# A change to a kernel

A Trainium2 kernel in Tile for eight cores. Each change is traced through the code before it is run; then its result is given, and at the end why.

## The inputs

From the reference program:

~~~python
kernel_name = 'mk_decoder_postln_d1_seqx_r4_7e9924'
~~~

The reference program's inputs, by name, type and shape, before any split over the cores:

~~~text
x: bfloat16 [4, 1024, 256]
ctx_1024: bfloat16 [4, 77, 256]
L0_attn_w_q: bfloat16 [256, 256]
L0_attn_w_k: bfloat16 [256, 256]
L0_attn_w_v: bfloat16 [256, 256]
L0_attn_w_o: bfloat16 [256, 256]
L0_xattn_Wq: bfloat16 [256, 256]
L0_xattn_bq: bfloat16 [256]
L0_xattn_Wk: bfloat16 [256, 256]
L0_xattn_bk: bfloat16 [256]
L0_xattn_Wv: bfloat16 [256, 256]
L0_xattn_bv: bfloat16 [256]
L0_ffn_gate_w: bfloat16 [256, 8]
L0_ffn_gate_b: bfloat16 [8]
L0_ffn_w1: bfloat16 [8, 256, 1024]
L0_ffn_b1: bfloat16 [8, 1024]
L0_ffn_w2: bfloat16 [8, 1024, 256]
L0_ffn_b2: bfloat16 [8, 256]
~~~

## The kernel

This version passes the check below. Parts that the changes do not touch are left out, as marked.

~~~python
import concourse.bass as bass
import concourse.tile as tile
from concourse import mybir
from concourse.masks import make_identity
F32 = mybir.dt.float32
F16 = mybir.dt.float16
BF = mybir.dt.bfloat16
I32 = mybir.dt.int32
ACT = mybir.ActivationFunctionType
ALU = mybir.AluOpType
AX = mybir.AxisListType
ET = mybir.EngineType
# ... lines 13 to 15 left out
def kernel(tc, ins, outs):
    nc = tc.nc
    V, S, T, G = nc.vector, nc.scalar, nc.tensor, nc.gpsimd
    pid = nc.sync.partition_id()
    half = pid % 2
    cst = tc.alloc_tile_pool(name="cst", bufs=1)
    wk = tc.alloc_tile_pool(name="wk", bufs=2)
    ps = tc.alloc_tile_pool(name="ps", bufs=2, space=bass.MemoryType.PSUM)
    def sb(shape, dt, name, tag=None):
        return cst.tile(shape, dt, name=name, tag=tag or name)
    x = ins["x"]
    xs = sb([128, 8, 256], BF, "xs")
    raw = {}
    def ldw(key, nm, eng):
        raw[key] = sb([128, 2, 256], BF, "w_" + key)
        eng.dma_start(out=raw[key][:], in_=ins[nm][:, :].rearrange("(t p) d -> p t d", p=128))
    ldw("q", "L0_attn_w_q", nc.scalar)
    ldw("k", "L0_attn_w_k", nc.scalar)
    nc.sync.dma_start(out=xs[:, 0:4, :], in_=x[0, bass.ds(half * 512, 512), :].rearrange("(p t) d -> p t d", p=128))
    nc.sync.dma_start(out=xs[:, 4:8, :], in_=x[0, bass.ds(512 - half * 512, 512), :].rearrange("(p t) d -> p t d", p=128))
    ldw("v", "L0_attn_w_v", nc.sync)
    ldw("o", "L0_attn_w_o", nc.sync)
    ctx = sb([77, 256], BF, "ctx")
    nc.sync.dma_start(out=ctx[:], in_=ins["ctx_1024"][0])
    for nm in ("Wq", "Wk", "Wv"):
        ldw("c" + nm, "L0_xattn_" + nm, nc.sync)
    bq = sb([128, 2, 1], BF, "bq")
    bk = sb([128, 2, 1], BF, "bk")
    bv = sb([1, 256], BF, "bv")
    gw = sb([128, 2, 8], BF, "gw")
    gb = sb([1, 8], BF, "gb")
    b2 = sb([8, 256], BF, "b2")
    w1 = sb([128, 8, 2, 1024], BF, "w1")
    w2 = sb([128, 8, 8, 256], BF, "w2")
    b1z = sb([128, 1024], BF, "b1z")
    sel = sb([128, 8, 256], BF, "sel")
    with nc.allow_non_contiguous_dma(reason="small"):
        nc.sync.dma_start(out=bq[:], in_=ins["L0_xattn_bq"][:].rearrange("(t p o) -> p t o", p=128, o=1))
        nc.sync.dma_start(out=bk[:], in_=ins["L0_xattn_bk"][:].rearrange("(t p o) -> p t o", p=128, o=1))
    nc.sync.dma_start(out=bv[:], in_=ins["L0_xattn_bv"][:].rearrange("(o d) -> o d", o=1))
    nc.sync.dma_start(out=gw[:], in_=ins["L0_ffn_gate_w"][:, :].rearrange("(t p) e -> p t e", p=128))
# ... lines 57 to 92 stand in the diff
    def xt(c, pro=False):
        p = ps.tile([128, 2, 4, 2, 128], BF, name="tpx", tag="sc") if pro else None
        for dh in range(2):
            q = p[:, dh, :, 0] if pro else ms([128, 4, 128], BF, "tpx")[:]
            for t in range(4):
                T.transpose(q[:, t, :], xs[:, 4 * c + t, dh * 128:(dh + 1) * 128], idb[:])
            o = xT[:, dh, c * 512:(c + 1) * 512].rearrange("p (t f) -> p t f", t=4)
            if dh == 0 or not pro:
                V.tensor_copy(o, q)
            else:
                S.activation(o, q, ACT.Copy)
    def wt(key):
        p = ms([128, 2, 2, 128], BF, "tpw")
        for dh in range(2):
            for ot in range(2):
                T.transpose(p[:, dh, ot, :], raw[key][:, ot, dh * 128:(dh + 1) * 128], idb[:])
        if key == "q":
            S.activation(wT[key][:, :, :, 0:16], p[:].rearrange("p a o (h d) -> p a (o h) d", d=16), ACT.Copy)
        elif key == "k":
            V.tensor_copy(wT[key][:, :, :, 0:16], p[:].rearrange("p a o (h d) -> p a (o h) d", d=16))
        else:
            V.tensor_copy(wT[key][:], p[:].rearrange("p a o d -> p a (o d)"))
    ksum = sb([128, 4], F32, "ksum")
    def wg(nm, g, dh):
        return wT[nm][:, dh, 4 * g:4 * g + 4, :].rearrange("p h d -> p (h d)")
    def proj_k(g, c, act=False):
        kp = ps.tile([128, 512], F32, name="kp", tag="avB", bufs=1) if act else ms([128, 512], F32, "kp")
        for dh in range(2):
            T.matmul(kp[:], lhsT=wg("k", g, dh), rhs=xT[:, dh, c * 512:(c + 1) * 512], start=dh == 0, stop=dh == 1)
        if c == 0:
            V.tensor_reduce(ksum[:, g:g + 1], kp[:, 0:256], axis=AX.X, op=ALU.add, apply_absolute_value=True)
        if act:
            S.activation(KT[:, g, c * 512:(c + 1) * 512], kp[:], ACT.Identity, bias=one16[:])
        else:
            V.tensor_scalar(KT[:, g, c * 512:(c + 1) * 512], kp[:], one16[:], None, op0=ALU.add)
    qps = {}
    def proj_q1(g, act=False):
        qp = ps.tile([128, 512], F32, name="qp", tag="avA", bufs=1) if act else ms([128, 512], F32, "qp")
        for dh in range(2):
            T.matmul(qp[:], lhsT=wg("q", g, dh), rhs=xT[:, dh, 0:512], start=dh == 0, stop=False, skip_group_check=True)
        aq = wk.tile([128, 512], F16, name="aq")
# ... lines 134 to 142 stand in the diff
        bl = wk.tile([128, 128], F16, name="bl")
        V.tensor_scalar(bl[:], blk[:], ksum[:, g:g + 1], -2.0 / 256.0, op0=ALU.mult, op1=ALU.mult)
        T.matmul(qp[:], lhsT=bl[:], rhs=aq[:], start=False, stop=True, skip_group_check=True)
        if act:
            for cs in (slice(0, 256), slice(256, 512)):
                V.tensor_scalar(Qz[:, g, 0, cs], qp[:, cs], mk[:, 0:1], None, op0=ALU.mult)
                S.activation(Qz[:, g, 1, cs], qp[:, cs], ACT.Copy, scale=mk[:, 1:2])
        else:
# ... lines 151 to 157 stand in the diff
            for dh in range(2):
                T.matmul(vp[:, k2, :], lhsT=xT[:, dh, (kt + k2) * 128:(kt + k2 + 1) * 128], rhs=wT["v"][:, dh, :],
                         start=dh == 0, stop=dh == 1)
        V.tensor_copy(VA[:, kt:kt + 2, :, 0:16], vp[:].rearrange("p k (h d) -> p k h d", d=16))
    ctxT = sb([128, 2, 77], BF, "ctxT")
    bkf = sb([128, 2, 1], F32, "bkf")
    K2T = sb([128, 2, 77], F16, "K2T")
    V2 = sb([77, 256], F16, "V2")
    GT = sb([128, 2, 77], F16, "GT")
    gbr = sb([1, 77], F16, "gbr")
    idh = sb([128, 128], F16, "idh")
    iotaf = sb([128, 128], F32, "iotaf")
    iob = sb([128, 128], BF, "iob")
# ... lines 171 to 192 stand in the diff
                T.transpose(p[:, g, :], wo[:, ot, 4 * g:4 * g + 4, :].rearrange("p h d -> p (h d)"), idb[:])
            V.tensor_copy(woT[:, :, ot * 128:(ot + 1) * 128], p[:])
            yield
    def context():
        wt("cWq")
        p = ms([128, 2, 128], BF, "tpc")
        for dh in range(2):
            T.transpose(p[:, dh, 0:77], ctx[:, dh * 128:(dh + 1) * 128], idb[:77, :77])
        V.tensor_copy(ctxT[:], p[:, :, 0:77])
        yield
        p = ms([128, 2, 77], F32, "k2p")
        for oh in range(2):
            for dh in range(2):
                T.matmul(p[:, oh, :], lhsT=raw["cWk"][:, dh, oh * 128:(oh + 1) * 128], rhs=ctxT[:, dh, :],
                         start=dh == 0, stop=dh == 1)
        for oh in range(2):
            V.tensor_scalar(K2T[:, oh, :], p[:, oh, :], bkf[:, oh, :], None, op0=ALU.add)
        yield
        p = ms([77, 256], F32, "v2p")
        for dh in range(2):
            T.matmul(p[:], lhsT=ctxT[:, dh, :], rhs=raw["cWv"][:, dh, :], start=dh == 0, stop=False)
        T.matmul(p[:], lhsT=ones[:, :77], rhs=bv[:], start=False, stop=True)
        V.tensor_copy(V2[:], p[:])
        yield
        p = ms([128, 2, 77], F32, "gp")
        for dh in range(2):
            for oh in range(2):
                T.matmul(p[:, dh, :], lhsT=wT["cWq"][:, oh, dh * 128:(dh + 1) * 128], rhs=K2T[:, oh, :],
                         start=oh == 0, stop=oh == 1)
        V.tensor_copy(GT[:], p[:])
        p = ms([1, 77], F32, "gbp")
        for oh in range(2):
            T.matmul(p[:], lhsT=bq[:, oh, :], rhs=K2T[:, oh, :], start=oh == 0, stop=oh == 1)
        V.tensor_copy(gbr[:], p[:])
        yield
    CH = [(0, 256), (256, 128), (384, 128)]
    AO = sb([128, 4, 512], F16, "AO")
    RL = sb([128, 4, 16], F32, "RL")
# ... lines 231 to 242 stand in the diff
                for j in range(4):
                    for r in range(2):
                        T.matmul(av[r][32 * j:32 * j + 32, :], lhsT=VA[64 * r:64 * r + 64, kt, 4 * g + j, :],
                                 rhs=P[64 * r:64 * r + 64, j // 2, k, j % 2, :], start=kt == 0, stop=kt == 7,
# ... lines 247 to 254 stand in the diff
                V.reciprocal(rr, lb[:, 16::32])
                V.transpose(lb[:], rr.unsqueeze(2).broadcast_to([128, nq // 32, 32]))
                G.tensor_tensor(AO[:, g, q0:q0 + nq], s[:], lb[:], op=ALU.mult)
        for c, (q0, nq) in enumerate(CH):
            nk = 256 // nq
            for g in range(4):
                for i in range(8 // nk):
                    sc = ps.tile([128, 2, nk, 2, nq], F32, name="sc", tag="sc")
                    for k in range(nk):
                        kt = nk * i + k
                        for cc in range(4):
                            for r in range(2):
                                T.matmul(sc[32 * cc:32 * cc + 32, r, k],
                                         lhsT=KT[64 * r:64 * r + 64, g, kt * 128 + 32 * cc:kt * 128 + 32 * cc + 32],
                                         rhs=Qz[64 * r:64 * r + 64, g, :, q0:q0 + nq], start=True, stop=True,
                                         skip_group_check=True, tile_position=(64 * r, 32 * cc))
# ... lines 271 to 289 stand in the diff
            V.bn_stats(st[:], y3[:, t, :])
            V.bn_aggr(mv[:, t, :], st[:])
        ve = wk.tile([128, nt], F32, name="ve" + nm)
# ... lines 293 to 298 stand in the diff
        p = ms([128, 2, nt, 128], F16, "tpa")
        for dh in range(2):
            for t in range(nt):
                T.transpose(p[:, dh, t, :], src[:, t, dh * 128:(dh + 1) * 128], idh[:])
        V.tensor_copy(dst[:], p[:].rearrange("p a t f -> p a (t f)"))
    st = {}
    def chain(c):
# ... lines 306 to 312 stand in the diff
                T.matmul(p[:, t, :], lhsT=AO[:, g, q0 + t * 128:q0 + (t + 1) * 128], rhs=woT[:, g, :],
                         start=g == 0, stop=g == 3)
# ... lines 315 to 322 stand in the diff
        sp = ms([128, nt, 77], F32, "sp")
        for t in range(nt):
            for dh in range(2):
                T.matmul(sp[:, t, :], lhsT=x1T[:, dh, t * 128:(t + 1) * 128], rhs=GT[:, dh, :], start=dh == 0, stop=False)
            T.matmul(sp[:, t, :], lhsT=ones[:], rhs=gbr[:], start=False, stop=True)
        mx = wk.tile([128, nt], F32, name="mx")
        V.tensor_reduce(mx[:], sp[:], axis=AX.X, op=ALU.max)
        nm = wk.tile([128, nt], F32, name="nm")
        V.tensor_scalar_mul(nm[:], mx[:], -1.0 / 16.0)
        A = wk.tile([128, nt, 77], F16, name="A")
        sm = wk.tile([128, nt], F32, name="sm")
        for t in range(nt):
            S.activation(A[:, t, :], sp[:, t, :], ACT.Exp, bias=nm[:, t:t + 1], scale=1.0 / 16.0, accum_out=sm[:, t:t + 1])
        rc = wk.tile([128, nt], F32, name="rc")
        V.reciprocal(rc[:], sm[:])
        yield 0.13 * nt, 1.4 if fast[0] else 2.0
        p = ms([77, nt, 128], F16, "tA")
        for t in range(nt):
            T.transpose(p[:, t, :], A[:, t, :], idh[:])
        AT = wk.tile([77, nt, 128], F16, name="AT")
        V.tensor_copy(AT[:], p[:])
        yield 0.07 * nt, 0.8
        p = ms([128, nt, 256], F32, "xp")
        for t in range(nt):
            T.matmul(p[:, t, :], lhsT=AT[:, t, :], rhs=V2[:], start=True, stop=True)
        y2 = wk.tile([128, nt, 256], F32, name="y2", tag="y", bufs=1)
# ... lines 349 to 356 stand in the diff
        lp = ms([128, nt, 8], F32, "lp")
        for t in range(nt):
            for dh in range(2):
                T.matmul(lp[:, t, :], lhsT=x2T[:, dh, t * 128:(t + 1) * 128], rhs=gw[:, dh, :], start=dh == 0, stop=False)
            T.matmul(lp[:, t, :], lhsT=ones[:], rhs=gb[:], start=False, stop=True)
        lg = wk.tile([128, nt, 8], F32, name="lg")
        V.tensor_copy(lg[:], lp[:])
        m8 = wk.tile([128, nt, 8], F32, name="m8")
        for t in range(nt):
            V.max(m8[:, t, :], lg[:, t, :])
        mask = wk.tile([128, nt, 8], BF, name="mask")
        V.tensor_tensor(mask[:], lg[:], m8[:, :, 1:2].broadcast_to([128, nt, 8]), op=ALU.is_ge)
        yield 0.12 * nt, 1.1
        pc = ms([128, 2, nt, 8], F32, "pc")
        mf = mask[:].rearrange("p t e -> p (t e)")
        T.matmul(pc[:, 0].rearrange("p t e -> p (t e)"), lhsT=triu[:], rhs=mf, start=True, stop=True)
        T.matmul(pc[:, 1].rearrange("p t e -> p (t e)"), lhsT=onesb[:], rhs=mf, start=True, stop=True)
        cnt = wk.tile([1, 8], F32, name="cnt")
        V.tensor_reduce(cnt[:], pc[0:1, 1].rearrange("p t e -> p e t"), axis=AX.X, op=ALU.max)
        cnti = wk.tile([1, 8], I32, name="cnti")
        V.tensor_single_scalar(cnti[:], cnt[:], 1.0, op=ALU.max)
        pos = wk.tile([128, nt, 8], F32, name="pos")
# ... lines 379 to 397 stand in the diff
            cnti[0:1, 0:8], engines=(ET.PE, ET.DVE, ET.Activation), min_val=1, max_val=128,
            skip_runtime_bounds_check_because="counts of 128 tokens clamped to at least 1")
        def shapes(eng, mults):
            one = eng.to_reg(1)
            consts = {k: eng.to_reg(k) for k in sorted({m for m in mults if m > 1} | {128})}
            spec = [(regs[e], m) for e in range(8) for m in mults]
            handles = []
            for q in range(0, len(spec), 4):
                part = spec[q:q + 4]
                rg = [eng.shape_register(16 * (c % 2) + q + i) for i in range(len(part))]
                eng.move_shape(rg, [[(one, n), (consts[128], consts[m]) if m > 1 else (one, one), (one, one), (one, one)]
                                    for n, m in part])
                handles += rg
            return {(e, m): handles[len(mults) * e + i] for e in range(8) for i, m in enumerate(mults)}
# ... lines 412 to 429 stand in the diff
        def ev(e, on_act, m, out, in_, relu=False):
            if on_act and fast[0]:
                r = hS[e, m]
                S.activation(out.shape_from_register(r), in_.shape_from_register(r), ACT.Relu if relu else ACT.Copy)
            else:
                r = hV[e, m]
                o, i = out.shape_from_register(r), in_.shape_from_register(r)
                if relu:
                    V.tensor_scalar(o, i, 0.0, None, op0=ALU.max)
                else:
                    V.tensor_copy(o, i)
        def flat(a):
            return a.rearrange("p a t s -> p (a t) s")
        def gather(e):
            xg = ms([128, 2, nt, 128], F32, "xg")
            r1 = hT[e, 1]
            for dh in range(2):
                for t in range(nt):
                    T.matmul(xg[:, dh, t, :].shape_from_register(r1), lhsT=x2s[c][:, t, dh * 128:(dh + 1) * 128],
                             rhs=OH[:, t, e, :].shape_from_register(r1), start=True, stop=True)
            xgs[e] = wk.tile([128, 2, nt, 128], BF, name="xgs")
            ev(e, False, 2 * nt, flat(xgs[e][:]), flat(xg[:]))
        def up_bank(e, hw, f0, n):
            r2 = hT[e, nt]
            for f in range(n):
                fc = f0 + f
                for dh in range(2):
                    T.matmul(hw[:, f].shape_from_register(r2) if nt == 2 else hw[:, f, 0].shape_from_register(r2),
# ... lines 458 to 461 left out
                T.matmul(hw[:, f].shape_from_register(r2) if nt == 2 else hw[:, f, 0].shape_from_register(r2),
                         lhsT=b1z[:, fc * 128:(fc + 1) * 128],
                         rhs=(se if nt == 2 else se[:, 0]).shape_from_register(r2), start=False, stop=True)
        def up(e):
            hh[e] = wk.tile([128, 8, nt, 128], BF, name="h")
            if fast[0]:
                n = 2 * per
                for i in range(8 // n):
                    hw = ps.tile([128, n, nt, 128], F32, name="hw", tag="sc")
                    up_bank(e, hw, n * i, n)
                    ev(e, (e + i) % 2 == 1 if nt == 1 else i == 1, 8, flat(hh[e][:, n * i:n * i + n]), flat(hw[:]), True)
                    yield
            else:
                for i in range(8 // per):
                    hw = ms([128, per, nt, 128], F32, "hp")
                    up_bank(e, hw, per * i, per)
                    ev(e, False, 4, flat(hh[e][:, per * i:per * i + per]), flat(hw[:]), True)
                    if i % 2 == 1:
                        yield
        def down(e):
            r2 = hT[e, nt]
            yT = ms([128, 2, nt, 128], F32, "yT")
            for q in range(2):
                for dh in range(2):
                    for fc in range(4 * q, 4 * q + 4):
                        T.matmul((yT[:, dh] if nt == 2 else yT[:, dh, 0]).shape_from_register(r2),
                                 lhsT=w2[:, e, fc, dh * 128:(dh + 1) * 128],
                                 rhs=(hh[e][:, fc] if nt == 2 else hh[e][:, fc, 0]).shape_from_register(r2),
                                 start=q == 0 and dh == 0 and fc == 0, stop=q == 1 and fc == 7, skip_group_check=True)
# ... lines 491 to 498 stand in the diff
                for dh in range(2):
                    T.transpose(yp[:, t, dh * 128:(dh + 1) * 128], yts[e][:, dh, t, :], idb[:])
            if fast[0]:
                S.activation(ysb[:, e, 0:nt], yp[:], ACT.Copy)
            else:
                V.tensor_copy(ysb[:, e, 0:nt], yp[:])
            todo.append(e)
        def scatter(limit):
            if not acc:
                acc.append(ps.tile([128, nt, 256], F32, name="acc", tag="avA", bufs=1) if fast[0]
                           else ms([128, nt, 256], F32, "acc"))
                for t in range(nt):
                    T.matmul(acc[0][:, t, :], lhsT=c8s[:, t, :], rhs=b2[:], start=t == 0, stop=False, skip_group_check=True)
            for _ in range(min(limit, len(todo))):
                e = todo.pop(0)
                for t in range(nt):
# ... lines 515 to 598 stand in the diff
        t0 = CH[c][0] // 128
        every[c] = sb([128, 8, nt * 256], BF, "every%d" % c, "early" if c == 1 else None)
        with tc.collective(replica_groups=[list(range(8))], shared_outs=[every[c][:]], sems=1) as cc:
            (recv,) = cc.sems
            cc.remote_dma_broadcast_einops(every[c][:], res[c][:].rearrange("p t d -> p (t d)"), remote_sem=recv,
                                           repeat="R p f -> S p R f")
            cc.wait_inc(recv, 16, acquire=[every[c][:]])
        of = outs[0][:, :, :].rearrange("b (h p t) d -> p (b h) t d", p=128, h=2)
        for r in range(0, 8, 4):
# ... lines 608 to 654 stand in the diff
                break
            used = step()
            if used is None:
                now[0] = max(now[0], min(s[2] for s in eligible()))
            else:
                now[0] += used
        assert not live
    for p_ in (ps, wk, cst):
        p_.release()
~~~

## The check

Each version is built for the chip and then run in the instruction-level simulator with its race detector on. The run must end, and the outputs must be finite and agree with the reference within bounds. A version can fail by a data race, a semaphore race, a deadlock, NaN or inf, wrong values, a read of memory that it has not written, or a refusal by the build. The simulator fills memory that was never written with NaN and refuses most reads of bytes that still belong to an earlier tile. Tile gives a tile its slot at its first write; tiles of one tag take their slots in the order in which the code first writes them, while other ready work may be reordered; a deadlock over slots is found when the kernel is built.

## Change 1, to the kernel above

~~~diff
--- before.py
+++ after.py
@@ -57,36 +57,41 @@
     nc.sync.dma_start(out=gb[:], in_=ins["L0_ffn_gate_b"][:].rearrange("(o d) -> o d", o=1))
     nc.sync.dma_start(out=b2[:], in_=ins["L0_ffn_b2"][:, :])
     idb = sb([128, 128], BF, "idb")
-    make_identity(nc, idb[:])
     KT = sb([128, 4, 1024], F16, "KT")
     Qz = sb([128, 4, 2, 512], F16, "Qz")
     VA = sb([128, 8, 16, 32], F16, "VA")
-    G.memset(VA[:].rearrange("p a b c -> p (a b c)").bitcast(F32), 0.0)
-    G.memset(VA[:, :, :, 16:17], 1.0)
     mk = sb([128, 2], F32, "mk")
-    for a in range(2):
-        for r in range(4):
-            V.memset(mk[32 * r:32 * r + 32, a:a + 1], 1.0 if r % 2 == a else 0.0)
     wT = {}
     for nm in ("q", "k"):
         wT[nm] = sb([128, 2, 16, 32], BF, "wT_" + nm)
-        V.memset(wT[nm][:].rearrange("p a b c -> p (a b c)").bitcast(F32), 0.0)
     for nm in ("v", "cWq"):
         wT[nm] = sb([128, 2, 256], BF, "wT_" + nm)
     wo = sb([128, 2, 16, 32], BF, "wo")
     woT = sb([128, 4, 256], BF, "woT")
     blk = sb([128, 128], F32, "blk")
-    V.memset(blk[:], 0.0)
-    for j in range(4):
-        V.memset(blk[32 * j:32 * j + 32, 32 * j + 16:32 * j + 17], 1.0)
     ones = sb([1, 128], BF, "ones")
-    V.memset(ones[:], 1.0)
     one16 = sb([128, 1], F32, "one16")
-    V.tensor_reduce(one16[:], idb[:, 16:128:32], axis=AX.X, op=ALU.add)
     onesb = sb([128, 128], BF, "onesb")
-    V.memset(onesb[:], 1.0)
     mhalf = sb([128, 2], F32, "mhalf")
-    V.memset(mhalf[:], -0.5)
+    zer = sb([128, 256], BF, "zer")
+    def early_consts():
+        make_identity(nc, idb[:])
+        G.memset(VA[:].rearrange("p a b c -> p (a b c)"), 1.0)
+        V.memset(zer[:], 0.0)
+        for nm in ("q", "k"):
+            V.memset(wT[nm][:].rearrange("p a b c -> p (a b c)").bitcast(F32), 0.0)
+        for c in range(2):
+            for r in range(4):
+                V.memset(mk[32 * r:32 * r + 32, c:c + 1], 1.0 if r % 2 == c else 0.0)
+        V.memset(blk[:], 0.0)
+        for j in range(4):
+            V.memset(blk[32 * j:32 * j + 32, 32 * j + 16:32 * j + 17], 1.0)
+        V.memset(ones[:], 1.0)
+        V.memset(onesb[:], 1.0)
+        V.memset(mhalf[:], -0.5)
+        V.tensor_reduce(one16[:], idb[:, 16:128:32], axis=AX.X, op=ALU.add)
+    def warm(dst, n, start=False):
+        T.matmul(dst, lhsT=zer[:, 0:128], rhs=zer[:, 0:n], start=start, stop=True, skip_group_check=True)
     def ms(shape, dt, name):
         return ps.tile(shape, dt, name=name, tag="ms")
     xT = sb([128, 2, 1024], BF, "xT", "early")
@@ -134,9 +139,7 @@
         if act:
             S.activation(aq[:], qp[:], ACT.Abs)
         else:
-            V.tensor_copy(aq[:], qp[:])
-            aqi = aq[:].bitcast(mybir.dt.uint16)
-            V.tensor_single_scalar(aqi, aqi, 0x7FFF, op=ALU.bitwise_and)
+            V.tensor_single_scalar(aq[:], qp[:], 0.0, op=ALU.abs_max)
         qps[g] = qp, aq
     def proj_q2(g, act=False):
         qp, aq = qps.pop(g)
@@ -151,7 +154,7 @@
             qt = wk.tile([128, 512], F16, name="qt")
             V.tensor_copy(qt[:], qp[:])
             V.tensor_scalar(Qz[:, g, 0, :], qt[:], mk[:, 0:1], None, op0=ALU.mult)
-            V.tensor_scalar(Qz[:, g, 1, :], qt[:], mk[:, 1:2], None, op0=ALU.mult)
+            G.tensor_scalar(Qz[:, g, 1, :], qt[:], mk[:, 1:2], None, op0=ALU.mult)
     def proj_v(kt):
         vp = ms([128, 2, 256], F32, "vp")
         for k2 in range(2):
@@ -171,22 +174,22 @@
     pidx = sb([128, 1], F32, "pidx")
     triu = sb([128, 128], BF, "triu")
     yb = [sb([128, 512], BF, "yb%d" % i) for i in range(2)]
-    def late_consts():
-        V.tensor_copy(idh[:], idb[:])
+    def pool_consts():
         G.iota(iotaf[:], [[1, 128]], base=0, channel_multiplier=0, allow_small_or_imprecise_dtypes=True)
         G.iota(pidx[:], [[0, 1]], base=0, channel_multiplier=1, allow_small_or_imprecise_dtypes=True)
         G.tensor_copy(iob[:], iotaf[:])
-        V.tensor_scalar(triu[:], iotaf[:], pidx[:], None, op0=ALU.is_gt)
+        G.memset(wo[:].rearrange("p a b c -> p (a b c)").bitcast(F32), 0.0)
         G.memset(b1z[:], 0.0)
         nc.sync.dma_start(out=b1z[0:8, :], in_=ins["L0_ffn_b1"][:, :])
         for i in range(2):
             G.memset(yb[i][:], 0.0)
         G.tensor_copy(sel[:], idb[:, 0:8].unsqueeze(2).broadcast_to([128, 8, 256]))
+        G.tensor_copy(wo[:, :, :, 0:16], raw["o"][:].rearrange("p t (h d) -> p t h d", d=16))
         G.tensor_copy(bkf[:], bk[:])
+    def late_consts():
+        V.tensor_copy(idh[:], idb[:])
+        V.tensor_scalar(triu[:], iotaf[:], pidx[:], None, op0=ALU.is_gt)
     def out_weights():
-        G.memset(wo[:].rearrange("p a b c -> p (a b c)").bitcast(F32), 0.0)
-        G.tensor_copy(wo[:, :, :, 0:16], raw["o"][:].rearrange("p t (h d) -> p t h d", d=16))
-        yield
         for ot in range(2):
             p = ms([128, 4, 128], BF, "tpo")
             for g in range(4):
@@ -231,12 +234,14 @@
     def attention():
         pend = []
         cur = {}
+        count = 0
         def run_av(q):
             c, g, i, P = q
             q0, nq = CH[c]
             nk = 256 // nq
             if i == 0:
-                cur["av"] = [ps.tile([128, nq], F32, name="av%d" % r, tag="av" + "AB"[r], bufs=1) for r in range(2)]
+                cur["t"] = [ps.tile([128, 512], F32, name="av%d" % r, tag="av" + "AB"[r], bufs=1) for r in range(2)]
+                cur["av"] = [t[:, 0:nq] for t in cur["t"]]
             av = cur["av"]
             for k in range(nk):
                 kt = nk * i + k
@@ -247,8 +252,8 @@
                                  skip_group_check=True, tile_position=(64 * r, 32 * j))
             if kt == 7:
                 s = wk.tile([128, nq], F32, name="avs")
-                V.tensor_copy(s[:], av[0][:])
-                V.tensor_tensor(s[:], s[:], av[1][:], op=ALU.add)
+                V.tensor_copy(s[:], av[0])
+                V.tensor_tensor(s[:], s[:], av[1], op=ALU.add)
                 lb = wk.tile([128, nq], F32, name="avl")
                 V.transpose(lb[:], s[:])
                 rr = RL[:, g, q0 // 32:(q0 + nq) // 32]
@@ -271,19 +276,22 @@
                     P = wk.tile([128, 2, nk, 2, nq], BF, name="P", bufs=3)
                     S.activation(P[:], sc[:], ACT.Exp, scale=0.25)
                     pend.append((c, g, i, P))
+                    count += 1
+                    if count % 2:
+                        continue
                     ended = None
-                    if len(pend) > 2:
+                    while len(pend) > 2:
                         q = pend.pop(0)
                         run_av(q)
                         if q[1] == 3 and (q[2] + 1) * (256 // CH[q[0]][1]) == 8:
                             ended = q[0]
-                    yield ended
+                    yield ended, (lambda n: warm(cur["t"][0][:, 256:256 + n], n)) if "t" in cur else None
         for q in pend:
             run_av(q)
-        yield len(CH) - 1
+        yield len(CH) - 1, None
     x2s = [sb([128, n // 128, 256], F16, "x2s%d" % c) for c, (_, n) in enumerate(CH)]
     res = [sb([128, n // 128, 256], BF, "res%d" % c) for c, (_, n) in enumerate(CH)]
-    def norm(nt, y3, nm, dst):
+    def norm_a(nt, y3, nm):
         mv = wk.tile([128, nt, 2], F32, name="mv" + nm)
         for t in range(nt):
             st = wk.tile([128, 6], F32, name="st" + nm)
@@ -293,6 +301,9 @@
         V.tensor_scalar_add(ve[:], mv[:, :, 1], 1e-5)
         rs = wk.tile([128, nt], F32, name="rs" + nm)
         G.tensor_tensor(rs[:], ve[:], mhalf[:, 0:nt], op=ALU.pow)
+        return mv, rs
+    def norm_b(nt, y3, mr, dst):
+        mv, rs = mr
         for t in range(nt):
             V.tensor_scalar(dst[:, t, :], y3[:, t, :], mv[:, t, 0:1], rs[:, t:t + 1], op0=ALU.subtract, op1=ALU.mult)
     def transp(nt, src, dst):
@@ -306,7 +317,7 @@
         q0, nq = CH[c]
         nt = nq // 128
         t0 = q0 // 128
-        k = 0.55 + 0.225 * nt
+        l1 = 1.4 + 0.85 * nt
         p = ms([128, nt, 256], F32, "op")
         for t in range(nt):
             for g in range(4):
@@ -315,8 +326,10 @@
         y = wk.tile([128, nt, 256], F32, name="y", tag="y", bufs=1)
         V.tensor_tensor(y[:], p[:], xs[:, t0:t0 + nt, :], op=ALU.add)
         x1h = wk.tile([128, nt, 256], F16, name="x1h")
-        norm(nt, y, "1", x1h)
-        yield 0.25 * nt, 4.3 * k
+        mr = norm_a(nt, y, "1")
+        yield 0.27 * nt, l1
+        norm_b(nt, y, mr, x1h)
+        yield 0.0, 0.3 + 0.33 * nt
         x1T = wk.tile([128, 2, nq], F16, name="x1T")
         transp(nt, x1h, x1T)
         yield 0.15 * nt, 0.9
@@ -349,8 +362,10 @@
         for t in range(nt):
             V.scalar_tensor_tensor(y2[:, t, :], p[:, t, :], rc[:, t:t + 1], x1h[:, t, :], op0=ALU.mult, op1=ALU.add)
         x2h = x2s[c]
-        norm(nt, y2, "2", x2h)
-        yield 0.13 * nt, 4.3 * k
+        mr = norm_a(nt, y2, "2")
+        yield 0.13 * nt, l1
+        norm_b(nt, y2, mr, x2h)
+        yield 0.0, 0.3 + 0.33 * nt
         x2T = wk.tile([128, 2, nq], F16, name="x2T")
         transp(nt, x2h, x2T)
         yield 0.15 * nt, 0.9
@@ -379,19 +394,32 @@
         V.scalar_tensor_tensor(pos[:], pc[:, 0], 1.0, mask[:], op0=ALU.add, op1=ALU.mult)
         V.tensor_scalar_add(pos[:], pos[:], -1.0)
         OH = wk.tile([128, nt, 8, 128], BF, name="OH", tag="OH%d" % nt, bufs=3 - nt)
-        for e in range(8):
-            for t in range(nt):
-                V.tensor_scalar(OH[:, t, e, :], iob[:], pos[:, t, e:e + 1], None, op0=ALU.is_equal)
         lm = wk.tile([128, nt, 8], F32, name="lm")
         V.tensor_tensor(lm[:], lg[:], m8[:, :, 0:1].broadcast_to([128, nt, 8]), op=ALU.subtract)
         ex = wk.tile([128, nt, 8], F32, name="ex")
         S.activation(ex[:], lm[:], ACT.Exp)
-        st[c] = OH, cnti, mask, ex
-        yield 0.07, 0.5 + 1.3 * nt
+        for e in range(8):
+            for t in range(nt):
+                V.tensor_scalar(OH[:, t, e, :], iob[:], pos[:, t, e:e + 1], None, op0=ALU.is_equal)
+            if (e + 1) * nt % 4 == 0 and e < 7:
+                yield 0.07 if (e + 1) * nt == 4 else 0.0, 0.65
+        em = wk.tile([128, nt, 8], F32, name="em")
+        V.tensor_tensor(em[:], ex[:], mask[:], op=ALU.mult)
+        es = wk.tile([128, nt], F32, name="es")
+        V.tensor_reduce(es[:], em[:], axis=AX.X, op=ALU.add)
+        er = wk.tile([128, nt, 1], F32, name="er")
+        V.reciprocal(er[:, :, 0], es[:])
+        TW = wk.tile([128, nt, 8, 2], BF, name="TW")
+        G.tensor_copy(TW[:, :, :, 0], pidx[:].unsqueeze(2).broadcast_to([128, nt, 8]))
+        V.tensor_tensor(TW[:, :, :, 1], em[:], er[:].broadcast_to([128, nt, 8]), op=ALU.mult)
+        C8 = wk.tile([128, nt, 8], BF, name="C8")
+        V.tensor_copy(C8[:], TW[:, :, :, 1])
+        st[c] = OH, cnti, TW, C8
+        yield 0.0, 0.8
     fast = [False]
     ysb = sb([128, 8, 2, 256], BF, "ysb")
     def moe(c):
-        OH, cnti, mask, ex = st.pop(c)
+        OH, cnti, TW, C8 = st.pop(c)
         nt = CH[c][1] // 128
         per = 4 // nt
         _, regs = nc.values_load_multi_w_load_instructions(
@@ -412,18 +440,8 @@
         hT = shapes(T, sorted({1, nt}))
         hV = shapes(V, [2 * nt, 8] if nt == 2 or fast[0] else [2, 4])
         hS = shapes(S, [2 * nt, 8]) if nt == 2 or fast[0] else None
-        em = wk.tile([128, nt, 8], F32, name="em")
-        V.tensor_tensor(em[:], ex[:], mask[:], op=ALU.mult)
-        es = wk.tile([128, nt], F32, name="es")
-        V.tensor_reduce(es[:], em[:], axis=AX.X, op=ALU.add)
-        er = wk.tile([128, nt, 1], F32, name="er")
-        V.reciprocal(er[:, :, 0], es[:])
-        TW = wk.tile([128, nt, 8, 2], BF, name="TW")
-        V.tensor_tensor(TW[:, :, :, 1], em[:], er[:].broadcast_to([128, nt, 8]), op=ALU.mult)
-        G.tensor_copy(TW[:, :, :, 0], pidx[:].unsqueeze(2).broadcast_to([128, nt, 8]))
-        C8 = wk.tile([128, nt, 8], BF, name="C8")
-        V.tensor_copy(C8[:], TW[:, :, :, 1])
         tws = wk.tile([128, nt, 8, 2], F32, name="tws")
+        twe = wk.tile([128, 8, nt, 2], F32, name="twe")
         CT = wk.tile([128, nt, 8, 128], BF, name="CT", bufs=1)
         c8s = wk.tile([8, nt, 128], BF, name="c8s")
         xgs, hh, yts, acc, todo = {}, {}, {}, [], []
@@ -491,8 +509,9 @@
             yts[e] = yb[e % 2][:, 0:nt * 256].rearrange("p (a t s) -> p a t s", a=2, t=nt)
             ev(e, True, 2 * nt, flat(yts[e]), flat(yT[:]))
         def weights(e):
+            V.tensor_copy(twe[:, e], tws[:, :, e, :])
             for t in range(nt):
-                G.tensor_scalar(CT[:, t, e, :], iob[:], tws[:, t, e, 0:1], tws[:, t, e, 1:2], op0=ALU.is_equal, op1=ALU.mult)
+                G.tensor_scalar(CT[:, t, e, :], iob[:], twe[:, e, t, 0:1], twe[:, e, t, 1:2], op0=ALU.is_equal, op1=ALU.mult)
         def turn(e):
             yp = (ps.tile([128, nt, 256], BF, name="yp", tag="avB", bufs=1) if fast[0] else ms([128, nt, 256], BF, "yp"))
             for t in range(nt):
@@ -515,84 +534,62 @@
                     T.matmul(acc[0][:, t, :], lhsT=CT[:, t, e, :], rhs=ysb[:, e, t, :], start=False, stop=True,
                              skip_group_check=True)
         gather(0)
-        yield 0.1, 0.5
         tw = ms([128, nt, 8, 2], F32, "twp")
         for t in range(nt):
             for e in range(8):
                 T.matmul(tw[:, t, e, :], lhsT=OH[:, t, e, :], rhs=TW[:, t, e, :], start=True, stop=True)
         V.tensor_copy(tws[:], tw[:])
+        yield 0.3, 0.3
         p = ms([8, nt, 128], BF, "c8t")
         for t in range(nt):
             T.transpose(p[:, t, :], C8[:, t, :], idb[:])
         V.tensor_copy(c8s[:], p[:])
-        yield 0.25 * nt, 0.3
-        u = 0.3 + 0.12 * nt
-        for e in range(8):
-            for i, _ in enumerate(up(e)):
-                if i == 0:
-                    if e > 0:
-                        turn(e - 1)
-                    weights(e)
-                    if nt == 2:
-                        yield u, 0.1
+        u = 0.2 + 0.15 * nt
+        for e in range(10):
             if e < 7:
                 gather(e + 1)
-            if fast[0] and e > 0:
-                scatter(8)
-            yield u, 0.2
-            down(e)
-            yield u, 0.2
-        turn(7)
+            if e < 8:
+                weights(e)
+                for _ in up(e):
+                    yield u, 0.1
+            if 1 <= e < 9:
+                down(e - 1)
+            if 2 <= e:
+                turn(e - 2)
+            if fast[0] and e > 2:
+                scatter(len(todo) - 1)
+            yield u, 0.1
         while todo:
-            yield 0.3, 0.3
             scatter(2)
+            yield 0.2, 0.3
         y3 = wk.tile([128, nt, 256], F32, name="y3", tag="y", bufs=1)
         V.tensor_tensor(y3[:], acc[0][:], x2s[c][:], op=ALU.add)
-        norm(nt, y3, "3", res[c])
+        mr = norm_a(nt, y3, "3")
+        yield 0.0, l3[nt]
+        norm_b(nt, y3, mr, res[c])
+        yield 0.0, 0.0
         share(c)
+    l3 = {1: 1.9, 2: 2.8}
     def load_moe():
         for e in range(8):
             nc.sync.dma_start(out=w1[:, e], in_=ins["L0_ffn_w1"][e].rearrange("(t p) f -> p t f", p=128))
             nc.sync.dma_start(out=w2[:, e], in_=ins["L0_ffn_w2"][e].rearrange("(t p) d -> p t d", p=128))
     def side_a():
-        proj_v(0)
-        yield 0.3, 0.6
-        xt(1)
-        yield 0.3, 0.6
-        proj_k(0, 1)
-        yield 0.3, 0.6
-        proj_v(2)
-        yield 0.3, 0.6
-        proj_q1(1)
-        yield 0.3, 0.6
-        proj_v(4)
-        yield 0.3, 0.6
-        proj_k(1, 0)
-        yield 0.3, 0.6
-        proj_q2(1)
-        proj_v(6)
-        yield 0.3, 0.6
-        late_consts()
-        yield 0.0, 0.9
-        proj_k(1, 1)
-        yield 0.3, 0.6
         ow = out_weights()
-        for g in (2, 3):
-            proj_q1(g)
-            yield 0.3, 0.6
-            proj_k(g, 0)
-            yield 0.3, 0.6
-            proj_q2(g)
-            yield 0.3, 0.6
-            proj_k(g, 1)
-            yield 0.3, 1.9
-            next(ow, None)
-            next(ow, None)
-            yield 0.3, 1.0
-        for _ in ow:
-            yield 0.3, 0.6
-        for _ in context():
-            yield 0.3, 0.6
+        cx = context()
+        seq = [(lambda: proj_k(0, 1), 0.53), (lambda: proj_v(2), 0.53),
+               (lambda: proj_q1(1), 0.53), (lambda: proj_k(1, 0), 0.53),
+               (lambda: proj_v(4), 0.53), (lambda: proj_q2(1), 0.3),
+               (lambda: proj_v(6), 0.53), (lambda: proj_k(1, 1), 0.53)]
+        seq += [(lambda: proj_q1(2), 0.53), (late_consts, 0.0), (lambda: next(ow), 0.3),
+                (lambda: proj_k(2, 0), 0.53), (lambda: proj_q2(2), 0.3),
+                (lambda: proj_k(2, 1), 0.53), (lambda: next(ow), 0.3),
+                (lambda: proj_q1(3), 0.53), (lambda: next(cx), 0.4),
+                (lambda: proj_k(3, 0), 0.53), (lambda: proj_q2(3), 0.3),
+                (lambda: proj_k(3, 1), 0.53), (lambda: next(cx), 0.1), (lambda: next(cx), 0.3), (lambda: next(cx), 0.3)]
+        for f, c in seq:
+            f()
+            yield c, 0.0
     every = {}
     def share(c):
         nt = CH[c][1] // 128
@@ -608,47 +605,60 @@
             nc.sync.dma_start(out=of[:, r:r + 4, t0:t0 + nt, :],
                               in_=every[c][:, r:r + 4, :].rearrange("p r (t d) -> p r t d", t=nt))
     load_moe()
+    now = [0.0]
+    live = []
+    def start(key, gen, lag=0.0):
+        live.append([key, gen, now[0] + lag])
+        live.sort(key=lambda s: s[0])
+    def eligible():
+        moes = [s for s in live if s[0][0] == 2][:1]
+        return [s for s in live if s[0][0] != 2] + moes
+    def step(left=9.9):
+        for s in eligible():
+            if s[2] <= now[0]:
+                got = next(s[1], None)
+                if got is None:
+                    live.remove(s)
+                    if s[0][0] == 1:
+                        start((2, s[0][1]), moe(s[0][1]))
+                    return 0.0
+                s[2] = now[0] + got[0] + got[1]
+                return got[0]
+        return None
     with tc.manual_schedule(engines={ET.PE, ET.Activation, ET.DVE}):
-        wt("q")
-        wt("k")
-        xt(0, True)
-        proj_q1(0, True)
-        proj_k(0, 0, True)
-        wt("v")
-        proj_q2(0, True)
-        now = [0.0]
-        live = []
-        def start(key, gen, lag=0.0):
-            live.append([key, gen, now[0] + lag])
-            live.sort(key=lambda s: s[0])
-        def eligible():
-            moes = [s for s in live if s[0][0] == 2][:1]
-            return [s for s in live if s[0][0] != 2] + moes
-        def step():
-            for s in eligible():
-                if s[2] <= now[0]:
-                    got = next(s[1], None)
-                    if got is None:
-                        live.remove(s)
-                        if s[0][0] == 1:
-                            start((2, s[0][1]), moe(s[0][1]))
-                        return 0.0
-                    s[2] = now[0] + got[0] + got[1]
-                    return got[0]
-            return None
-        start((0, 0), side_a())
-        for ended in attention():
-            if ended is not None:
-                start((1, ended), chain(ended), 2.6 if ended < 2 else 1.5)
-            used = 0.0
-            for _ in range(3):
-                got = step()
-                if got is None:
-                    break
-                used += got
-                if got > 0.0:
-                    break
-            now[0] += max(0.96, 0.42 + (0.19 if used else 0.0) + used)
+        with tc.manual_schedule(engines={ET.Pool}):
+            early_consts()
+            pool_consts()
+            wp = ms([128, 256], F32, "wp")
+            for i in range(12):
+                warm(wp[:], 256, True)
+            wt("q")
+            wt("k")
+            xt(0, True)
+            proj_q1(0, True)
+            proj_k(0, 0, True)
+            wt("v")
+            xt(1)
+            proj_q2(0, True)
+            proj_v(0)
+            start((0, 0), side_a())
+            for ended, filler in attention():
+                if ended is not None:
+                    start((1, ended), chain(ended), 2.6 if ended < len(CH) - 1 else 1.5)
+                used = 0.0
+                t0 = now[0]
+                for _ in range(20):
+                    got = step()
+                    if got is None or used + got > 1.0:
+                        used += got or 0.0
+                        break
+                    used += got
+                    now[0] += got
+                    if used > 0.55:
+                        break
+                if used < 0.15 and filler:
+                    filler(256)
+                now[0] = t0 + max(1.91, 0.98 + used)
         fast[0] = True
         for _ in range(1000):
             if not live:
~~~

### Trace

1. Hunks in order.
 - Constants are split into `early_consts`. `VA` is filled with 1.0 throughout, and `zer` and `warm` are new.
 - `aq` comes from one `abs_max`. `Qz[:, g, 1]` moves to Pool.
 - `pool_consts`/`late_consts` are split, with the `wo` fill now in `pool_consts`.
 - `av` tiles become `[128, 512]` (tags avA, avB). Attention works in pairs and yields a filler.
 - `norm` becomes `norm_a` and `norm_b` with a yield between, in `chain` (twice) and `moe`.
 - The one-hot loop gains yields, and the TW/C8 work moves into `chain`.
 - `moe` gets `twe`, a pipelined loop over ten trips, and `l3`.
 - `side_a` becomes a list, and `step` and the driver loop change. Pool joins `manual_schedule`.

2. `VA` all ones: do columns 17 to 31 corrupt the attention? Those rows of `av` now hold the denominator, as row 16 already did, so `AO` there is about 1. `woT` comes from `wo`, which is zeroed before `wo[:, :, :, 0:16]` is written, so those rows meet zero weights. Values stay right.

3. Operands: `abs_max` with 0.0 of a PSUM input gives |x| into an SBUF F16 tile. Pool's `Qz` input is `qt`, in SBUF. `weights` feeds Pool from `twe`, also SBUF, written by the `V.tensor_copy` just above. No Pool operand is in PSUM.

4. Does the filler damage the accumulation? It writes columns 256:512 of the avA bank with `start=False`, zeros times zeros. Earlier, the `start=kt==0` matmuls at j = 0..3 covered all four quadrants. The Trainium skill's PSUM page says such a start clears the written bits of the whole 2 KiB bank over the quadrants written, so the first filler overwrites and later ones add zero. Columns 0:nq with nq at most 256 are not touched. PSUM totals: sc 2 x 4096 B = 4 banks, ms 2, avA 1, avB 1, which is 8.

5. Are `side_a` products emitted before attention reads them? One driver round follows every two counts.
 - Round 1: `proj_k(0,1)`, `proj_v(2)` (0.53 + 0.53 exceeds 1.0, break).
 - Round 2: `proj_q1(1)`, `proj_k(1,0)`.
 - Round 3: `proj_v(4)`, `proj_q2(1)`.
 - Round 4: `proj_v(6)`, `proj_k(1,1)`.

 Count 9 (g=1) follows round 4, so `Qz` and `KT` for g=1 are there. `run_av` of kt 4 and 5 falls at count 8, after `proj_v(4)`. g=2 (count 17) has its data by round 7; g=3 (count 25) has it by round 10. `context` has four yields and the list calls `next(cx)` four times; `ow` has two and two. `side_a` ends at round 12.

6. `P` has `bufs=3`, while `pend` reaches four at even counts. At count 4 ACT writes P3 before `run_av(P0)` is emitted. That `run_av` is on PE, directly behind the sc matmuls of the same count, and needs nothing from P3. If orders are kept per engine, PE advances and frees the slot.

7. The `norm` split: which tiles live over the new yield? In `chain`, `y` and `y2` are both `tag="y", bufs=1`, and `y3` in `moe` has the same tag and one slot. Formerly `norm` read the tile fully before its yield. Now `norm_b` reads `y3[:, t, :]` on DVE after `yield 0.27 * nt, l1` or `yield 0.13 * nt, l1`. Can another generator write a "y" tile in that gap?

8. Rounds of the driver, T(n) being the clock at round n. With `used` below 0.93, each round adds exactly 1.91.
 - c=0 has 32 entries. Entries 31 and 32 are popped at count 34, so chain(0) starts at round 17 with lag 2.6. It is due at round 19 (3.82 later).
 - Round 19: `op`, `y`, `norm_a`. nt=2, `l1` = 1.4 + 1.7 = 3.1, cost 0.54; due T19 + 3.64, so round 21.
 - Round 21: `norm_b`, due +0.96, so round 22.
 - Round 22: `transp`, +1.2, so round 23.
 - Round 23: scores and Exp, 0.26 + 2.0 = 2.26 (fast is False), so round 25.
 - Round 25: `AT`, 0.14 + 0.8, so round 26.
 - Round 26: `xp`, `y2`, `norm_a`; 0.26 + 3.1 = 3.36, so round 28.

9. Chain(1): c=1 has nk=2, 16 entries, counts 33 to 48. Entry 48 is popped at count 50, so `start((1, 1), ...)` happens at round 25 with lag 2.6 (`ended < len(CH) - 1`). It is due at T25 + 2.6, reached at round 27 (T25 + 3.82).

10. Round 27: `eligible` lists (1,0) first, but its due time T26 + 3.36 exceeds T26 + 1.91. (1,1) is due, so `step` runs chain(1)'s first segment, which emits `V.tensor_tensor(y[:], p[:], xs[...])` into a fresh "y" tile. Chain(0)'s `norm_b(nt, y2, mr, x2h)` comes out only in round 28.

11. Consequence: the new `y` needs the only slot of tag "y", held by `y2` until all its readers finish. Those readers include `norm_b` on DVE. Both lie inside `tc.manual_schedule(engines={ET.PE, ET.Activation, ET.DVE})`, so DVE keeps the written order: the write of `y` stands before the reads of `y2`. The write waits for the release, and the release waits for instructions behind that write on the same engine. Unlike step 6, no other engine can free the slot, and no line adds a second buffer.

12. Does the pipelined `moe` loop add anything? At trip e, `hh[e]` and `hh[e-1]` are live, two slots. `xgs[e+1]` and `xgs[e]` are live, two slots. `down(e-1)` writes `yb[(e-1) % 2]`, last read by `turn(e-3)` one trip earlier. These close. `y3` across `yield 0.0, l3[nt]` repeats the exposure of step 7.

13. Weighing: fillers, constants and emission order hold. The single "y" slot is held over a scheduling yield, and the fixed driver arithmetic puts another chain's write in the gap, independent of input values. The forecast is a slot deadlock, found when the kernel is built.

Verdict before the run: it deadlocks (chance of passing: 8 in 100).

### Result

The version deadlocked.

~~~text
concourse.bass_interp.DeadlockException: Deadlock detected!
Tile TW_3166 (needed by I-3167, InstTensorCopy from kernel.py::413) is waiting for a slot of tag 'TW' (without tag= or offset=, a tile's tag is its name) of pool 'wk' (bufs=2); all of that tag's slots are held by TW_2477, TW_2819.
Tile y_1968 (needed by I-1969, InstTensorTensor from kernel.py::327) is waiting for a slot of tag 'y' (without tag= or offset=, a tile's tag is its name) of pool 'wk' (bufs=1); all of that tag's slots are held by y2_1871.
If the tiles on a line above must be live at the same time, raise bufs= for their tag or give some of them another tag.
Core 0, ins I-1973, InstBNStats from kernel.py::298 deadlocked waiting for instruction I-1969, InstTensorTensor from kernel.py::327 to complete in instruction I-1973
Core 0, ins I-1974, InstBNStatsAggregate from kernel.py::299 deadlocked waiting for instruction I-1973, InstBNStats from kernel.py::298 to complete in instruction I-1974
Core 0, ins I-1976, InstTensorScalarPtr from kernel.py::301 deadlocked waiting for instruction I-1974, InstBNStatsAggregate from kernel.py::299 to complete in instruction I-1976
Core 0, ins I-1978, InstTensorTensor from kernel.py::303 deadlocked waiting for instruction I-1976, InstTensorScalarPtr from kernel.py::301 to complete in instruction I-1978
Core 0, ins I-2051, InstTensorScalarPtr from kernel.py::308 deadlocked waiting for instruction I-1976, InstTensorScalarPtr from kernel.py::301 to start in instruction I-2051
Core 0, ins I-2052, InstTensorScalarPtr from kernel.py::308 deadlocked waiting for instruction I-2051, InstTensorScalarPtr from kernel.py::308 to start in instruction I-2052
Core 0, ins I-2125, InstTensorCopy from kernel.py::255 deadlocked waiting for instruction I-2052, InstTensorScalarPtr from kernel.py::308 to start in instruction I-2125
[cut]
~~~

## Trying a fix

Steps 7 to 11 found this fault: `y_1968` at I-1969 is the `y` of chain 1, and `y2_1871` is chain 0's tile, whose `norm_b` reads stand later in DVE order. `TW_3166` only follows: `TW_2477` and `TW_2819` wait for work behind that stall. `y3` gets the same cure.

~~~diff
--- before.py
+++ after.py
@@ -314,4 +314,8 @@
         V.tensor_copy(dst[:], p[:].rearrange("p a t f -> p a (t f)"))
     st = {}
+    def ytile(c, nt, name):
+        if c == 0:
+            return wk.tile([128, nt, 256], F32, name=name, tag="y", bufs=1)
+        return sb([128, nt, 256], F32, name, "w_q" if c == 1 else "w_k")
     def chain(c):
         q0, nq = CH[c]
@@ -324,5 +328,5 @@
                 T.matmul(p[:, t, :], lhsT=AO[:, g, q0 + t * 128:q0 + (t + 1) * 128], rhs=woT[:, g, :],
                          start=g == 0, stop=g == 3)
-        y = wk.tile([128, nt, 256], F32, name="y", tag="y", bufs=1)
+        y = ytile(c, nt, "y")
         V.tensor_tensor(y[:], p[:], xs[:, t0:t0 + nt, :], op=ALU.add)
         x1h = wk.tile([128, nt, 256], F16, name="x1h")
@@ -359,5 +363,5 @@
         for t in range(nt):
             T.matmul(p[:, t, :], lhsT=AT[:, t, :], rhs=V2[:], start=True, stop=True)
-        y2 = wk.tile([128, nt, 256], F32, name="y2", tag="y", bufs=1)
+        y2 = ytile(c, nt, "y2")
         for t in range(nt):
             V.scalar_tensor_tensor(y2[:, t, :], p[:, t, :], rc[:, t:t + 1], x1h[:, t, :], op0=ALU.mult, op1=ALU.add)
@@ -563,5 +567,5 @@
             scatter(2)
             yield 0.2, 0.3
-        y3 = wk.tile([128, nt, 256], F32, name="y3", tag="y", bufs=1)
+        y3 = ytile(c, nt, "y3")
         V.tensor_tensor(y3[:], acc[0][:], x2s[c][:], op=ALU.add)
         mr = norm_a(nt, y3, "3")
~~~

Each chunk now has its own slot, and its `y`, `y2` and `y3` follow one another. Chunks 1 and 2 need 1024 bytes, exactly what `w_q` and `w_k` held, and both weights are dead after `wt`. SBUF does not grow. `moe(0)` reads the first `TW` before chain 2 writes the third, so two slots suffice there. The risk left is a fault in the long untested tail that this deadlock hid. Chance of passing: 80 in 100.

The patched version stopped with an error in the simulator.

~~~text
concourse.bass_interp.WorkerFailure: Worker process crashed during simulation: 1 (exit code 1), 2 (exit code 1), 3 (exit code 1), 4 (exit code 1), 5 (exit code 1), 6 (exit code 1), 7 (exit code 1), 8 (exit code 1)
Worker 1 raised NotImplementedError: DVE TensorScalarPtr wait:S[PE_88]>=105 out=[dt.float16@aq_389_set:[[512, 128], [1, 512]]] in=[dt.float32@qp_386_set:[[512, 128], [1, 512]], 0] op0=AluOpType.abs_max reverse0=False op1=AluOpType.bypass reverse1=False apply_transpose=False is_tensor_scalar_addr=False is_scalar_tensor_tensor=False is_tensor_tensor_scan=False negate_second_output=False  layer=timed_kernel: abs_max has no VectorE implementation on trn2 (neuron-cc rejects it); use GpSimd
(The other workers' errors are in this exception's `raised`, and on stderr.)
~~~

### A second try, on top of the first

The run shows the first fault is gone: the slots close, the build ends, and all eight workers now simulate. A second fault, hidden by the deadlock, appears. The quoted message is worker 1's; the others are said to be elsewhere. It names a DVE instruction with output `aq_389_set`, input `qp_386_set` and `op0=AluOpType.abs_max`, and says that VectorE has no such operation on trn2. The only printed source is the `else` arm of `proj_q1`, where change 1 put one `abs_max` in place of a copy and a mask; step 3 took it as valid. The advice to use GpSimd cannot be followed directly, since `qp` is in PSUM, which, by the Trainium skill's PSUM page, GpSimd cannot access. The repair has to supply the absolute value through supported DVE operations: copy to F16, then clear the sign bit with `0x7FFF`. ACT's `Abs` would also do, but adds work beside the `Exp` calls. No other printed line uses `abs_max`.

~~~diff
--- before.py
+++ after.py
@@ -140,5 +140,7 @@
             S.activation(aq[:], qp[:], ACT.Abs)
         else:
-            V.tensor_single_scalar(aq[:], qp[:], 0.0, op=ALU.abs_max)
+            V.tensor_copy(aq[:], qp[:])
+            aqi = aq[:].bitcast(mybir.dt.uint16)
+            V.tensor_single_scalar(aqi, aqi, 0x7FFF, op=ALU.bitwise_and)
         qps[g] = qp, aq
     def proj_q2(g, act=False):
~~~

The two operations ran in the kernel that passed, and give |x| in F16 for every value, so `proj_q2` reads what it read before. One extra DVE instruction in place takes no new tile and leaves the driver's clock and emission order as they are, so the slot arithmetic stands. What remains is a fault later in the run that this early stop still hides, such as an operand refused or a wrong value in the reordered `moe`. Chance of passing: 82 in 100.

The patched version passed the check.

The run confirms that both patches together pass the check; the patched version was not run on a chip. The patch cures the slot cycle and the unsupported operation. It gives up only the single-instruction absolute value: the split `norm`, its overlap between chunks and two `TW` slots stay. The separate storage for `y3` was not tested alone. Beyond `y3`, already mended, the printed code shows no further place to mend.

## Why change 1 failed

A tile's slot is free only when all its readers have finished, and under `manual_schedule` DVE keeps the written order. So where the last read of a first tile stands behind it on the same engine, no second tile of the same tag may be written between that first tile's write and its last read unless a slot is left for it. This comes from the code and the first message. Before the change `norm` wrote all its reads ahead of the yield, so one slot served every chunk. In the patched version each chunk has its own slot.

A second rule showed once the build ended: VectorE on trn2 has no implementation of `abs_max`. The rule comes from the simulator's message, which adds that neuron-cc rejects the operation. Before the change, `V.tensor_copy` and the mask `0x7FFF` kept that arm of `proj_q1` to operations that VectorE has.

On a chip. The build stops while the instructions are being ordered, so no program exists and nothing reaches a chip.

The trace in hindsight. The forecast of a slot deadlock was right, and steps 7 to 11 decided it. The trace named `TW` only in step 1 and did not count its slots; the passing run, with two slots kept, bears out that its line was a consequence. Step 12's exposure of `y3` was never reached separately.

Step 3 checked where the operands of `abs_max` lie, but not whether VectorE has the operation, and took it as valid; the second message refutes that. The first try's forecast looked for a hidden fault in the tail, while this one sat in `proj_q1`. The patched version passed with the changes that steps 2, 4 and 6 examine still in it.

To carry over. When a function that reads a single-slot tile is split by a scheduler yield, work out which other generators can run in the gap and write a tile of the same tag; under a fixed per-engine order the later read then sits behind the write that waits for it. When a change swaps an operation, check that the engine has it, as well as where its operands lie.
